# Windowed attention with relative position bias and top-two expert routing

A Trainium2 kernel in raw Bass, and a series of changes to it. Each change is traced through the code, then its result is given.

The kernel first builds a relative position bias: TensorE spreads window coordinates, VectorE turns them into one-hot rows, and matmuls gather table rows into PSUM groups that `bias_of` copies into `bias`. Sixteen tiles of 128 tokens then pass through a software pipeline of `slot_` steps, in which TensorE, ScalarE, VectorE and Pool each work on tiles of different age for normalisation, attention, output projection and gating. Meanwhile the sync queue streams expert weights through `raw1` and `raw2`, and ScalarE and Pool split them into high and low parts. Token rows are scattered to `routed` in DRAM, 37 expert blocks are processed, and the gated results are added back. All ordering between engines and DMAs comes from explicit semaphores.

## The inputs

The reference program's inputs, by name, type and shape:

~~~text
x: float32 [8, 192, 16, 16]
L0_conv_Wq: float32 [192, 192]
L0_conv_Wk: float32 [192, 192]
L0_conv_Wv: float32 [192, 192]
L0_conv_Wo_w: float32 [192, 192]
L0_conv_Wo_b: float32 [192]
L0_conv_rel_pos_bias: float32 [12, 225]
L0_conv_rel_coords: int32 [64, 64]
L0_ffn_gate_w: float32 [192, 6]
L0_ffn_gate_b: float32 [6]
L0_ffn_w1: float32 [6, 192, 768]
L0_ffn_b1: float32 [6, 768]
L0_ffn_w2: float32 [6, 768, 192]
L0_ffn_b2: float32 [6, 192]
~~~

## The kernel

This version passes the check below. Parts that the changes do not touch are left out, as marked.

~~~python
import concourse.bass as bass
from concourse import mybir
from contextlib import ExitStack
import numpy as np
B, C, IMG = 8, 192, 16
WIN = 8
L = WIN * WIN
NH, HD = 12, 16
P = 128
N = B * IMG * IMG
NT = N // P
CH = C // 2
PAIRS = CH // (2 * HD)
E, F = 6, 768
FT = F // P
NREL = (2 * WIN - 1) ** 2
CAP = N + P
PADROW = E * CAP
NBLK = (2 * N + E * (P - 1)) // P
ROW = C + 2
SKIP = 1 << 20
EP = 8
PART = 3
REST = C - P
NCH = 2 * E
EARLY = [("rest", 0), ("down", 0), ("rest", 1), ("down", 1), ("rest", 2), ("down", 2), ("rest", 3), ("down", 3),
         ("rest", 4), ("rest", 5)]
NEARLY = len(EARLY)
DOWN0 = 4
NPART = 2 * E + NCH
HW_F = F // 2
RC = 512
NSTEP = L * L // RC
MS = RC // L
GM = 14
NGRP = -(-L // GM)
NLOAD = 9
_at = {}
_n = 0
for _name, _w in (("ident", P), ("before", P), ("parity", 2), ("experts", 2 * E), ("region", E),
                  ("relrow", 2)):
    _at[_name] = (_n, _n + _w)
    _n += _w
NCONST = _n
def constants():
    c = np.zeros((P, NCONST), np.float32)
    p = np.arange(P)
    def put(name, v):
        a, b = _at[name]
        c[:, a:b] = v
# ... lines 51 to 53 left out
    put("experts", np.tile(np.arange(E), 2)[None, :])
# ... lines 55 to 61 left out
def program(nc, x, wqT, wkT, wvT, woT, wo_b, relT, coords, gate_w, gate_b, w1, b1, w2, b2,
# ... lines 63 to 65 left out
    ALU, ACT, AX = mybir.AluOpType, mybir.ActivationFunctionType, mybir.AxisListType
    NEG = -3.0e38
    routed = nc.dram_tensor("routed", [PADROW + P, ROW], f32, kind="Internal").ap()
    made = nc.dram_tensor("made", [2 * N, C], f32, kind="Internal").ap()
    with ExitStack() as ctx:
        def sb(name, shape, dt=f32):
            return ctx.enter_context(nc.sbuf_tensor(name, shape, dt))
        def sem(name):
            return ctx.enter_context(nc.semaphore(name))
        cst = sb("cst", [P, NCONST])
        places = sb("places", [P, 2 * NT + 1], i32)
        wq, wk, wv = (sb(n, [CH, 2, C]) for n in ("wq", "wk", "wv"))
        wo = sb("wo", [CH + 1, 2, C])
        gw = sb("gw", [CH + 1, 2, EP])
        w1h, w1m, w1l = (sb(n, [P, E, F], f32r) for n in ("w1h", "w1m", "w1l"))
        w1e = sb("w1e", [REST + 2, E, F], f32r)
        w2s = sb("w2s", [P, E * FT, 2 * C], f32r)
        b2all = sb("b2all", [P, E * C])
        raw1 = [sb(f"raw1_{n}", [P, F]) for n in range(2)]
        raw2 = [sb(f"raw2_{n}", [P, FT // 2, C]) for n in range(2)]
        bias = sb("bias", [P, PART, NH, L], bf16)
        eye = sb("eye", [P, P], bf16)
        ones = sb("ones", [P, P], bf16)
        earlier = sb("earlier", [P, P], bf16)
        arena = sb("arena", [P, 4 * RC])
        c_block = arena[0:1, 3 * RC:3 * RC + NBLK * E].rearrange("p (a b) -> p a b", a=NBLK)
        c_upto = arena[0:1, 3 * RC + NBLK * E:3 * RC + NBLK * E + E * E].rearrange("p (a b) -> p a b", a=E)
        c_row = arena[0:1, 3 * RC + (NBLK + E) * E:3 * RC + (NBLK + E) * E + NBLK]
        c_all = arena[0:1, 3 * RC:3 * RC + (NBLK + E) * E + NBLK]
        split = sb("split", [P, 4 * RC], f32r)
        hTh = split[:, 0:F].rearrange("p (f t) -> p f t", f=FT)
        hTl = split[:, F:2 * F].rearrange("p (f t) -> p f t", f=FT)
        ytok = sb("ytok", [P, NT, C])
        b1raw = b2all[0:E, 0:F]
        b1parts = [w1l[0:E, E - 1 - k, :] for k in range(2)]
        xin = sb("xin", [CH, 2, P])
        xpad = sb("xpad", [P, ROW])
        xn = xpad[:, 0:C]
        xnT = sb("xnT", [CH, 2, P])
        qT = sb("qT", [CH, 2, P])
        kbd = sb("kbd", [CH, 2, 2, 2, L])
# ... lines 107 to 152 left out
        bank = [ctx.enter_context(nc.psum_tensor(f"bank{n}", [P, 512], f32)) for n in range(4)]
        up_ps = ctx.enter_context(nc.psum_tensor("up_ps", [P, 4, 512], f32))
        s_ps = up_ps[:, 0:3, 0:2 * P]
        bank7 = up_ps[:, 3, :]
        def banks_pT(t):
            a, b = (up_ps[:, 0, :], up_ps[:, 1, :]) if t.last() else (bank7, bank[3])
            return a[:, 0:3 * P], b[:, 0:3 * P]
        def gathered(m):
            g = m // GM
            at = up_ps[:, g, :] if g < 4 else bank[1][:, :]
            return at[:, m % GM * 3 * NH:(m % GM + 1) * 3 * NH]
        def bank_y(par):
            return bank[1 + 2 * par]
        def bank_o(t):
            return up_ps[:, 2, :] if t.last() else bank[1]
        ident = cst[:, slice(*_at["ident"])]
        before = cst[:, slice(*_at["before"])]
        parity = cst[:, slice(*_at["parity"])]
        experts = cst[:, slice(*_at["experts"])].rearrange("p (k e) -> p k e", k=2)
        region = cst[:, slice(*_at["region"])]
        relrow = cst[:, slice(*_at["relrow"])]
        s_const, s_bload = sem("s_const"), sem("s_bload")
        s_crd = sem("s_crd")
        s_xin = sem("s_xin")
        s_raw1 = [sem("s_raw10"), sem("s_raw11")]
        s_raw2 = [sem("s_raw20"), sem("s_raw21")]
        s_set, s_rel, s_apart = sem("s_set"), sem("s_rel"), sem("s_apart")
        s_parts, s_rows = sem("s_parts"), sem("s_rows")
        s_cast, p_crd, p_bc, s_hot, p_gat, s_bias = (sem(n) for n in ("s_cast", "p_crd", "p_bc", "s_hot", "p_gat", "s_bias"))
        s_hi, s_lo = sem("s_hi"), sem("s_lo")
        (p_x, p_xn, p_qk, p_v, p_s, p_pT, p_o, p_oT, p_y, p_xl, p_gate, p_pos) = (
            sem(n) for n in ("p_x", "p_xn", "p_qk", "p_v", "p_s", "p_pT", "p_o", "p_oT", "p_y", "p_xl", "p_gate", "p_pos"))
        a_qk, a_exp, a_pT, a_xn, a_xl, a_row, a_o, a_v = (
            sem(n) for n in ("a_qk", "a_exp", "a_pT", "a_xn", "a_xl", "a_row", "a_o", "a_v"))
        v_max, v_sub, v_x, v_mv, v_xn, v_inv, v_o = (
            sem(n) for n in ("v_max", "v_sub", "v_x", "v_mv", "v_xn", "v_inv", "v_o"))
        v_top, v_topi, v_pick, v_cnt, v_gap = (sem(n) for n in ("v_top", "v_topi", "v_pick", "v_cnt", "v_gap"))
        v_y, v_st2, v_mv2, v_xl, v_sp, v_slot, v_seen = (
            sem(n) for n in ("v_y", "v_st2", "v_mv2", "v_xl", "v_sp", "v_slot", "v_seen"))
        g_ve, g_rs, g_ve2, g_rs2, g_dst = (sem(n) for n in ("g_ve", "g_rs", "g_ve2", "g_rs2", "g_dst"))
        s_scat = [sem("s_scat0"), sem("s_scat1")]
        p_tot, v_tab, v_gate, a_gate, s_pad = (sem(n) for n in ("p_tot", "v_tab", "v_gate", "a_gate", "s_pad"))
        s_rowin = [sem("s_rowin0"), sem("s_rowin1")]
        p_bx, p_up, p_hT, p_dn = (sem(n) for n in ("p_bx", "p_up", "p_hT", "p_dn"))
        a_hi, a_gelu, a_ylow = (sem(n) for n in ("a_hi", "a_gelu", "a_ylow"))
        v_lo, v_bxh, v_bx, v_ring, v_yrow = (sem(n) for n in ("v_lo", "v_bxh", "v_bx", "v_ring", "v_yrow"))
        s_b2, g_b2 = sem("s_b2"), sem("g_b2")
        s_made = [sem("s_made0"), sem("s_made1")]
        s_back = [sem(f"s_back{n}") for n in range(B)]
        s_table = sem("s_table")
        v_z1, v_z, p_z, a_z = (sem(n) for n in ("v_z1", "v_z", "p_z", "a_z"))
        s_out = sem("s_out")
        FIRST, LAST = -2, NT + 2
        LOOP_A = 2
        class Tile:
            def __init__(self, i, d):
                self.n, self.par, self.fixed = 2 * i + d, d % 2, isinstance(i, int)
                self.pair = i + d // 2
            def there(self, ahead=0):
                return not self.fixed or 0 <= self.n + ahead < NT
            def last(self):
                return self.fixed and self.n == NT - 1
            def after(self, k):
                return not self.fixed or self.n >= k
        def wait_apart(eng, semaphore, value):
            eng.wait_ge(semaphore, value)
            eng.sem_inc(s_apart, 1)
        def windows(ap):
            return ap.rearrange("p (i w j) -> p w i j", i=WIN, w=2)
        def windowed(ap):
            return ap.rearrange("p (w i j) -> p w i j", w=2, i=WIN)
# ... lines 224 to 228 left out
        def pad_rows(eng, first):
            eng.wait_ge(g_dst, 3)
            eng.wait_ge(v_tab, 2)
            for e in range(first, E, 2):
                at = eng.value_load(pad_i[0:1, e:e + 1], min_val=e * CAP, max_val=e * CAP + N)
                eng.dma_start(routed[bass.ds(at, P), :], xpad[:, :]).then_inc(s_pad, 16)
        @block.sync
        def _(sp):
            def load_x(t):
                if not t.there():
                    return
                if t.after(1):
                    sp.wait_ge(p_x, t.n)
                sp.dma_start(xin[:, :, :], x_v[bass.ds(t.pair, 1), :, :, t.par * P:(t.par + 1) * P]
                             .rearrange("b p k n -> (b p) k n")).then_inc(s_xin, 16)
            def load_first(e):
                sp.dma_start(raw1[0][:, :], w1[bass.ds(e, 1), 0:P, :].rearrange("a p f -> (a p) f")).then_inc(s_raw1[0], 16)
            def load_rest(e):
                for n in range(2):
                    sp.dma_start(raw1[e % 2][n * REST:(n + 1) * REST, :], w1[e, P:C, :]).then_inc(s_raw1[e % 2], 16)
            def load_down(c, par):
                sp.dma_start(raw2[par][:, :, :], w2_v[bass.ds(c, 1), :, :, :].rearrange("a p f n -> (a p) f n")).then_inc(s_raw2[par], 16)
            def load_early(n):
                kind, m = EARLY[n]
                if m >= 2:
                    sp.wait_ge(s_lo, EARLY.index((kind, m - 2)) + 1)
                if kind == "rest":
                    load_rest(m)
                else:
                    load_down(m, m % 2)
# ... lines 259 to 267 left out
            sp.dma_start(places[:, :], place_d).then_inc(s_bload, 16)
            for n in range(4):
                load_early(n)
            load_x(Tile(0, 1))
            for n in range(4, 8):
                load_early(n)
            load_x(Tile(0, 2))
            for n in range(8, NEARLY):
                load_early(n)
            sp.wait_ge(s_lo, EARLY.index(("rest", 4)) + 1)
            load_first(0)
            def slot_(i, r):
                load_x(Tile(i, r + 3))
                if r == 0 and (not isinstance(i, int) or DOWN0 + i < NCH):
                    if isinstance(i, int) and i == 0:
                        sp.wait_ge(s_lo, EARLY.index(("down", 2)) + 1)
                    elif isinstance(i, int) and i >= E + 1:
                        sp.wait_ge(s_lo, NEARLY + 2 * E + i - E)
                    else:
                        sp.wait_ge(s_lo, NEARLY + 2 * i)
                    load_down(DOWN0 + i, 0)
                if r == 1 and (not isinstance(i, int) or i + 1 < E):
                    sp.wait_ge(s_lo, NEARLY + 2 * i + 1)
                    load_first(i + 1)
            for s in range(0, 2 * LOOP_A):
                slot_(s // 2, s % 2)
            sp.wait_ge(s_parts, 2)
            for k in range(2):
                sp.dma_start(w1e[REST + k:REST + k + 1, :, :].bitcast(f32),
                             b1parts[k].bitcast(f32)).then_inc(s_rows, 16)
            with sp.Fori(LOOP_A, E - 1) as i:
                slot_(i, 0)
                slot_(i, 1)
            for s in range(2 * E - 2, LAST):
                slot_(s // 2, s % 2)
            sp.dma_start(b2all[:, :], b2.rearrange("e c -> (e c)").partition_broadcast(P)).then_inc(s_b2, 16)
            sp.wait_ge(s_bias, NGRP)
            sp.dma_start(c_all, table_d).then_inc(s_table, 16)
            pad_rows(sp, 0)
            sp.dma_start(routed[PADROW:PADROW + P, :], xpad[:, :]).then_inc(s_pad, 16)
            for n in range(2):
                sp.wait_ge(s_scat[n], 32 * (NT // 2))
            sp.wait_ge(s_pad, 16 * (E + 1))
            sp.wait_ge(v_tab, 12)
            def load_rows(b, par):
                if not isinstance(b, int) or b >= 2:
                    sp.wait_ge(v_ring, b - 1)
                at = sp.value_load(off_i[0:1, bass.ds(b, 1)], min_val=0, max_val=PADROW)
                sp.dma_start(rowin[par][:, :], routed[bass.ds(at, P), :]).then_inc(s_rowin[par], 16)
            load_rows(0, 0)
            load_rows(1, 1)
# ... lines 319 to 332 left out
        def _(pool):
            def rstd_of(t, ready, mv_, veps_, rstd_, g_v, g_r, eps):
                if not t.there():
                    return
                wait_apart(pool, ready, t.n + 1)
                pool.tensor_scalar(veps_[:, :], mv_[:, 1:2], eps, None, ALU.add).then_inc(g_v, 1)
                pool.wait_ge(g_v, t.n + 1)
                pool.tensor_tensor(rstd_[:, :], veps_[:, :], half_neg[:, :], ALU.pow).then_inc(g_r, 1)
            def first_lo(e):
                pool.tensor_tensor(w1l[:, bass.ds(e, 1), :].rearrange("p a f -> p (a f)"), raw1[0][:, :],
                                   w1h[:, bass.ds(e, 1), :].rearrange("p a f -> p (a f)").bitcast(f32),
                                   ALU.subtract).then_inc(s_lo, 1)
            def rest_lo(e):
                pool.tensor_tensor(w1e[0:REST, e, :], raw1[e % 2][0:REST, :], w1m[0:REST, e, :].bitcast(f32),
                                   ALU.subtract).then_inc(s_lo, 1)
            def down_lo(c, par):
                pool.tensor_tensor(w2s[:, bass.ds(c * (FT // 2), FT // 2), C:2 * C], raw2[par][:, :, :],
                                   w2s[:, bass.ds(c * (FT // 2), FT // 2), 0:C].bitcast(f32), ALU.subtract).then_inc(s_lo, 1)
            def early_lo(n):
                pool.wait_ge(s_hi, n + 1)
                kind, m = EARLY[n]
                if kind == "rest":
                    rest_lo(m)
                else:
                    down_lo(m, m % 2)
            def slot_(i, r):
                rstd_of(Tile(i, r - 2), v_mv2, mv2, veps2, rstd2, g_ve2, g_rs2, 1e-5)
                t = Tile(i, r - 3)
                if t.there():
                    pool.wait_ge(a_row, t.n + 1)
                    wait_apart(pool, v_slot, t.n + 1)
                    for k in range(2):
                        pool.indirect_dma_start(
                            out=routed[:, :], out_offset=bass.IndirectOffsetOnAxis(ap=slot[t.par][:, k:k + 1], axis=0),
                            in_=row[t.par][k][:, :], in_offset=None).then_inc(s_scat[t.par], 16)
                rstd_of(Tile(i, r + 2), v_mv, mv, veps, rstd, g_ve, g_rs, 1e-6)
                if r == 1 and (not isinstance(i, int) or 0 <= i < E):
                    pool.wait_ge(s_hi, NEARLY + 2 * i + 1)
                    first_lo(i)
                if r == 0 and (not isinstance(i, int) or 1 <= i and DOWN0 + i <= NCH):
                    pool.wait_ge(s_hi, NEARLY + (2 * i if not isinstance(i, int) or i <= E else E + i))
                    down_lo(DOWN0 - 1 + i, 0)
# ... lines 375 to 381 left out
            for s in range(0, 2 * LOOP_A):
                slot_(s // 2, s % 2)
            pool.wait_ge(s_rows, 16 * 2)
            with pool.Fori(LOOP_A, E) as i:
                slot_(i, 0)
                slot_(i, 1)
            for s in range(2 * E, NT):
                slot_(s // 2, s % 2)
            pool.wait_ge(p_xn, NT)
            pool.memset(xpad[:, :], 0.0).then_inc(g_dst, 1)
            pool.wait_ge(g_dst, 1)
            pool.tensor_copy(xpad[:, C:C + 1].bitcast(i32), places[:, 2 * NT:2 * NT + 1]).then_inc(g_dst, 2)
            for s in range(NT, LAST + 1):
                slot_(s // 2, s % 2)
# ... lines 396 to 398 left out
            def add_b2(b, par):
                e = pool.value_load(exp_i[0:1, bass.ds(b, 1)], min_val=0, max_val=E - 1)
                pool.wait_ge(a_ylow, b + 1)
                pool.tensor_tensor(ylow[par][:, :], ylow[par][:, :], b2all[:, bass.ds(e * C, C)], ALU.add).then_inc(g_b2, 1)
            def store_rows(b, par):
                add_b2(b, par)
                wait_apart(pool, v_yrow, b + 1)
                pool.indirect_dma_start(
                    out=made[:, :], out_offset=bass.IndirectOffsetOnAxis(ap=dest[par][:, :], axis=0),
                    in_=yrow[par][:, 0:C], in_offset=None, bounds_check=bound, oob_is_err=False).then_inc(s_made[par], 16)
            with pool.Fori(0, NBLK // 2) as i:
                store_rows(2 * i, 0)
                store_rows(2 * i + 1, 1)
            if NBLK % 2:
                store_rows(NBLK - 1, 0)
        @block.scalar
        def _(act):
            act.dma_start(cst[:, :], const_d).then_inc(s_const, 16)
            for k, a in enumerate((0, NREL - P)):
                act.dma_start(relraw[:, k, :], relT[a:a + P, :]).then_inc(s_const, 16)
            def xn_flip(t):
                act.wait_ge(p_xn, t.n + 1)
                if t.after(1):
                    act.wait_ge(p_v, t.n)
                for k in range(2):
                    ins = act.activation(windowed(xnT[:, k, :]), windows(bank[0][0:CH, k * P:(k + 1) * P]), ACT.Copy)
                ins.then_inc(a_xn, 1)
            def turned(t):
                act.wait_ge(p_pT, t.n + 1)
                if t.after(1):
                    act.wait_ge(p_o, t.n)
                act.activation(pT[:, 0:3, :], banks_pT(t)[0].rearrange("p (a b) -> p a b", a=3), ACT.Copy).then_inc(a_pT, 1)
                act.activation(pT[:, 3:6, :], banks_pT(t)[1].rearrange("p (a b) -> p a b", a=3), ACT.Copy).then_inc(a_pT, 1)
            def exponentials(t):
                act.wait_ge(v_sub, t.n + 1)
                act.activation(prob[t.par], prob[t.par], ACT.Exp).then_inc(a_exp, 1)
# ... lines 435 to 445 left out
            def xl_flip(t):
                act.wait_ge(p_xl, t.n + 1)
                if t.after(1):
                    act.wait_ge(p_gate, t.n)
                act.activation(xlT[0:CH, :, :], bank7[0:CH, 0:2 * P].rearrange("p (k n) -> p k n", k=2),
                               ACT.Copy).then_inc(a_xl, 1)
            def o_flip(t):
                act.wait_ge(p_oT, t.n + 1)
                if t.after(1):
                    act.wait_ge(p_y, t.n)
                for k in range(2):
                    ins = act.activation(windows(oT[0:CH, k, :]), windowed(bank_o(t)[0:CH, k * P:(k + 1) * P]), ACT.Copy)
                ins.then_inc(a_o, 1)
            def values(t):
                act.wait_ge(p_v, t.n + 1)
                if t.after(2):
                    act.wait_ge(p_o, t.n - 1)
                for h in range(2):
                    for w in range(2):
                        ins = act.activation(
                            vbd[t.par][h * L:(h + 1) * L, w, :, h, 0:HD],
                            bank[3][w * L:(w + 1) * L, 0:C].rearrange("p (j h d) -> p j h d", h=2, d=HD)[:, :, h, :], ACT.Copy)
                ins.then_inc(a_v, 1)
            def second_row(t):
                if t.after(2):
                    act.wait_ge(s_scat[t.par], 32 * t.pair)
                act.wait_ge(v_xl, t.n + 1)
                act.activation(row[t.par][1][:, 0:C], row[t.par][0][:, 0:C], ACT.Copy).then_inc(a_row, 1)
            def slot_(i, r):
                new, soon, now, last, old = (Tile(i, r + d) for d in (2, 1, 0, -1, -2))
                if last.there():
                    turned(last)
                if now.there():
                    exponentials(now)
                if soon.there():
                    projected(soon)
                if old.there():
                    xl_flip(old)
                if last.there():
                    o_flip(last)
                if soon.there():
                    values(soon)
                if old.there():
                    second_row(old)
                if new.there():
                    xn_flip(new)
                if r == 0 and (not isinstance(i, int) or 0 <= i < E):
                    act.wait_ge(s_raw1[0], 16 * E + 16 * (i + 1))
                    act.activation(w1h[:, bass.ds(i, 1), :].rearrange("p a f -> p (a f)"), raw1[0][:, :],
                                   ACT.Copy).then_inc(s_hi, 1)
                if r == 1 and (not isinstance(i, int) or 0 <= i and DOWN0 + i < NCH):
                    act.wait_ge(s_raw2[0], 16 * DOWN0 // 2 + 16 * (i + 1))
                    down_hi(DOWN0 + i, 0)
            def down_hi(c, par):
                act.activation(w2s[:, bass.ds(c * (FT // 2), FT // 2), 0:C], raw2[par][:, :, :], ACT.Copy).then_inc(s_hi, 1)
            def early_hi(n):
                kind, m = EARLY[n]
                if kind == "rest":
                    act.wait_ge(s_raw1[m % 2], 32 * (m // 2 + 1))
                    act.activation(w1m[:, m, :], raw1[m % 2][:, :], ACT.Copy).then_inc(s_hi, 1)
                else:
                    act.wait_ge(s_raw2[m % 2], 16 * (m // 2 + 1))
                    down_hi(m, m % 2)
            for n in range(3):
                early_hi(n)
            xn_flip(Tile(0, 0))
            for n in range(3, 8):
                early_hi(n)
            slot_(-1, 1)
            for n in range(8, NEARLY):
                early_hi(n)
            for s in range(0, 2 * LOOP_A):
                slot_(s // 2, s % 2)
            with act.Fori(LOOP_A, E) as i:
                slot_(i, 0)
                slot_(i, 1)
            for s in range(2 * E, LAST):
                slot_(s // 2, s % 2)
            pad_rows(act, 1)
            act.wait_ge(v_gap, NT)
            act.activation(gates[:, 1, :], gtmp[:, :], ACT.Exp).then_inc(a_gate, 1)
            def gelu(b):
                act.wait_ge(p_up, b + 1)
                if not isinstance(b, int) or b >= 1:
                    act.wait_ge(p_hT, b)
                act.activation(hid.rearrange("p (n c) -> p n c", n=2), up_ps[:, 0:2, 0:HW_F], ACT.Gelu).then_inc(a_gelu, 1)
            def hi(b):
                act.wait_ge(p_hT, b + 1)
                if not isinstance(b, int) or b >= 1:
                    act.wait_ge(p_dn, b)
                for n in range(2):
                    act.activation(hTh[:, 3 * n:3 * n + 3, :], up_ps[:, 2 + n, 0:3 * P].rearrange("p (a b) -> p a b", a=3),
                                   ACT.Copy).then_inc(a_hi, 1)
            def ylow_(b, par):
                act.wait_ge(p_dn, b + 1)
                if not isinstance(b, int) or b >= 2:
                    act.wait_ge(v_yrow, b - 1)
                act.activation(ylow[par][:, :], bank_y(par)[:, C:2 * C], ACT.Copy).then_inc(a_ylow, 1)
            def blk(b, par):
                hi(b)
                if not isinstance(b, int) or b + 1 < NBLK:
                    gelu(b + 1)
                ylow_(b, par)
# ... lines 549 to 556 left out
            for b in range(B):
                act.wait_ge(p_z, 2 * b + 2)
                act.activation(oc[b], bank[2 + b % 2][0:CH, :].rearrange("p (k n) -> p k n", k=2),
                               ACT.Copy).then_inc(a_z, 1)
        @block.vector
        def _(dve):
# ... lines 563 to 572 left out
            dve.wait_ge(s_crd, 16)
            dve.tensor_copy(crdf[:, :], crdi[:, :]).then_inc(s_cast, 1)
            dve.wait_ge(s_const, 16 * 3)
            dve.tensor_copy(eye[:, :], ident)
            dve.tensor_scalar(seen[:, :], experts[:, 0, :], float(CAP // P), None, ALU.mult)
            dve.tensor_copy(rel3[:, :, :, 0], relraw[:, :, :]).then_inc(s_rel, 1)
            dve.wait_ge(p_crd, 1)
            dve.tensor_copy(crdc[:, :], bank[2][0:L, 0:L]).then_inc(s_cast, 1)
            dve.tensor_copy(earlier[:, :], before)
            dve.wait_ge(s_set, 1)
            for n in range(2):
                for h in range(2):
                    ins = dve.memset(vbd[n][h * L:(h + 1) * L, :, :, h, HD], 1.0)
            ins.then_inc(s_set, 1)
            def rel_part(k):
                of = relrest[k - 2] if k >= 2 else relraw
                dve.wait_ge(s_rel, 2 * k - 1)
                dve.tensor_tensor(relrest[k - 1][:, :, :], of[:, :, :], rel3[:, :, :, k - 1], ALU.subtract).then_inc(s_rel, 1)
                dve.wait_ge(s_rel, 2 * k)
                dve.tensor_copy(rel3[:, :, :, k], relrest[k - 1][:, :, :]).then_inc(s_rel, 1)
            rel_part(1)
            rel_part(2)
            def one_hots(n):
                dve.wait_ge(p_bc, n + 1)
                for k in range(2):
                    ins = dve.tensor_scalar(hot[k][:, n * MS:(n + 1) * MS, :].rearrange("p m l -> p (m l)"),
                                            bank[2 + n % 2][:, :], relrow[:, k:k + 1], None, ALU.is_equal)
                ins.then_inc(s_hot, 1)
            def bias_of(g):
                a, b = g * GM, min(L, (g + 1) * GM)
                at = up_ps[:, g, :] if g < 4 else bank[1][:, :]
                dve.wait_ge(p_gat, g + 1)
                dve.tensor_copy(bias[:, :, :, a:b], at[:, 0:(b - a) * PART * NH]
                                .rearrange("p (m h t) -> p t h m", h=NH, t=PART)).then_inc(s_bias, 1)
            def x_in(t):
                dve.wait_ge(p_x, t.n + 1)
                dve.tensor_copy(ytok[:, bass.ds(t.n, 1), :].rearrange("p a c -> p (a c)"), bank[0][:, 0:C])
                if t.after(1):
                    wait_apart(dve, v_mv, t.n)
                dve.bn_stats(st[:, :], bank[0][:, 0:C]).then_inc(v_x, 1)
                if t.after(1):
                    dve.wait_ge(g_ve, t.n)
                    dve.wait_ge(v_xn, t.n)
                wait_apart(dve, v_x, t.n + 1)
                dve.bn_aggr(mv[:, :], st[:, :]).then_inc(v_mv, 1)
            def x_normed(t):
                dve.wait_ge(g_rs, t.n + 1)
                if t.after(1):
                    dve.wait_ge(p_xn, t.n)
                dve.tensor_scalar(xn[:, :], bank[0][:, 0:C], mv[:, 0:1], rstd[:, 0:1],
                                  ALU.subtract, ALU.mult).then_inc(v_xn, 1)
# ... lines 624 to 635 left out
            def rows_of(t):
                dve.wait_ge(g_rs2, t.n + 1)
                if t.after(2):
                    dve.wait_ge(s_scat[t.par], 32 * t.pair)
                dve.tensor_scalar(row[t.par][0][:, 0:C], ytok[:, bass.ds(t.n, 1), :].rearrange("p a c -> p (a c)"),
                                  mv2[:, 0:1], rstd2[:, 0:1], ALU.subtract, ALU.mult).then_inc(v_xl, 1)
            def weighed(t):
# ... lines 643 to 645 left out
                o3 = bank_o(t)[:, 0:NH * (HD + 1)].rearrange("p (h d) -> p h d", h=NH)
                dve.reciprocal(inv[:, :], o3[:, :, HD]).then_inc(v_inv, 1)
                dve.wait_ge(v_inv, t.n + 1)
                if t.after(1):
                    dve.wait_ge(p_oT, t.n)
                dve.tensor_tensor(osb[:, :].rearrange("p (h d) -> p h d", h=NH), o3[:, :, 0:HD],
                                  inv[:, :].unsqueeze(2).to_broadcast([P, NH, HD]), ALU.mult).then_inc(v_o, 1)
            def places_of(t):
                for k in range(2):
                    dve.tensor_copy(row[t.par][k][:, C:C + 1].bitcast(i32), places[:, bass.ds(2 * t.n + k, 1)])
            def choose(t):
# ... lines 657 to 666 left out
                dve.tensor_tensor(pick[t.par][:, :, :], experts, topi[:, 0:2].unsqueeze(2).to_broadcast([P, 2, E]),
                                  ALU.is_equal).then_inc(v_pick, 1)
                dve.wait_ge(v_pick, t.n + 1)
                if t.after(2):
# ... lines 671 to 674 left out
            def residual(t):
                dve.wait_ge(p_y, t.n + 1)
                yt = ytok[:, bass.ds(t.n, 1), :].rearrange("p a c -> p (a c)")
                dve.tensor_tensor(yt, bank_o(t)[:, 0:C], yt, ALU.add).then_inc(v_y, 1)
# ... lines 679 to 690 left out
            def moments(t):
# ... lines 692 to 699 left out
                dve.bn_aggr(mv2[:, :], st2[:, :]).then_inc(v_mv2, 1)
            def slot_(i, r):
                new, now, last, old = Tile(i, r + 2), Tile(i, r), Tile(i, r - 1), Tile(i, r - 2)
                if now.there():
                    soft(now)
                if old.there():
                    rows_of(old)
                if new.there():
                    x_in(new)
                if last.there():
                    weighed(last)
                if new.there():
                    x_normed(new)
                if old.there():
                    places_of(old)
                    choose(old)
                if last.there():
                    residual(last)
                if old.there():
                    places_found(old)
                if last.there():
                    moments(last)
            for n in range(NSTEP):
                one_hots(n)
                if n == 1:
                    x_in(Tile(0, 0))
                if n == 4:
                    x_normed(Tile(0, 0))
            for g in range(NGRP):
                bias_of(g)
            x_in(Tile(0, 1))
            x_normed(Tile(0, 1))
            slot_(0, 0)
            dve.wait_ge(s_bload, 16 * NLOAD)
            dve.tensor_copy(b1parts[0], b1raw).then_inc(s_parts, 1)
            slot_(0, 1)
            dve.wait_ge(s_parts, 1)
            dve.tensor_tensor(b1parts[1], b1raw, b1parts[0].bitcast(f32), ALU.subtract).then_inc(s_parts, 1)
            for s in range(2, 2 * LOOP_A):
                slot_(s // 2, s % 2)
            with dve.Fori(LOOP_A, NCH // 2) as i:
                slot_(i, 0)
                slot_(i, 1)
            for s in range(NCH, LAST + 1):
                slot_(s // 2, s % 2)
            step = [0]
            def then(ins):
                step[0] += 1
                ins.then_inc(v_tab, 1)
                dve.wait_ge(v_tab, step[0])
            dve.wait_ge(s_table, 16)
            dve.wait_ge(p_tot, 1)
            dve.tensor_copy(pad_i[:, :], bank[0][0:1, 0:E])
            then(dve.scalar_tensor_tensor(out=tot_f[:, :], in0=bank[0][0:1, 0:E], scalar=float(P - 1), in1=region[0:1, :],
                                          op0=ALU.add, op1=ALU.subtract))
# ... lines 755 to 778 left out
            def x_parts(b, par):
# ... lines 780 to 784 left out
                dve.tensor_copy(xe[0:REST, :], rest)
                dve.tensor_copy(xm[0:REST, :], rest).then_inc(v_bxh, 1)
                dve.tensor_copy(ring[:, bass.ds(b, 1)], rowin[par][:, C:C + 1].bitcast(i32)).then_inc(v_ring, 1)
                dve.wait_ge(v_bxh, b + 1)
                dve.tensor_tensor(xl, first, xh.bitcast(f32), ALU.subtract)
                dve.tensor_tensor(xm[REST:P, :], rest, xm[0:REST, :].bitcast(f32), ALU.subtract).then_inc(v_bx, 1)
            def lo(b):
                for n in range(2):
                    dve.wait_ge(a_hi, 2 * b + n + 1)
                    dve.tensor_tensor(hTl[:, 3 * n:3 * n + 3, :], up_ps[:, 2 + n, 0:3 * P].rearrange("p (a b) -> p a b", a=3),
                                      hTh[:, 3 * n:3 * n + 3, :].bitcast(f32), ALU.subtract).then_inc(v_lo, 1)
# ... lines 796 to 804 left out
            def blk(b, par, turn):
                lo(b)
                if not isinstance(b, int) or b + 2 < NBLK:
                    x_parts(b + 2, par)
                if not isinstance(b, int) or b >= 1:
                    y_out(b - 1, 1 - par, turn)
# ... lines 811 to 830 left out
            dve.wait_ge(v_gate, 2)
            for t in range(0, NT, 2):
                for k in range(2):
                    gated(t, k)
                    gated(t + 1, k)
        @block.tensor
        def _(pe):
            def mm(o, a, b_, start=True, stop=True):
                return pe.matmul(o, a, b_, start=start, stop=stop)
            def spread(n):
                if n >= 2:
                    pe.wait_ge(s_hot, n - 1)
                for q in range(MS):
                    ins = mm(bank[2 + n % 2][:, q * L:(q + 1) * L],
                             eye[0:L, n * MS + q:n * MS + q + 1].to_broadcast([L, P]), crdc[:, :])
                ins.then_inc(p_bc, 1)
            def gather(n):
                pe.wait_ge(s_hot, n + 1)
                for m in range(n * MS, (n + 1) * MS):
                    for k in range(2):
                        for w in range(2):
                            ins = mm(gathered(m)[w * L:(w + 1) * L, :], hot[k][:, m, :],
                                     rel3[:, k, :, :].rearrange("p h t -> p (h t)"), start=k == 0, stop=k == 1)
                    if m % GM == GM - 1 or m == L - 1:
                        ins.then_inc(p_gat, 1)
            def x_turn(t):
                pe.wait_ge(s_xin, 16 * (t.n + 1))
# ... lines 858 to 862 left out
            def xn_turn(t):
                pe.wait_ge(v_xn, t.n + 1)
                pe.wait_ge(v_x, t.n + 1)
                for k in range(2):
                    ins = pe.transpose(bank[0][0:CH, k * P:(k + 1) * P], xn[:, k * CH:(k + 1) * CH], ident)
                ins.then_inc(p_xn, 1)
            def position(t, part):
                if not t.there():
                    return
                if t.fixed and t.n == 0:
                    pe.wait_ge(s_bias, NGRP)
                if t.after(1):
                    pe.wait_ge(v_sub, t.n)
# ... lines 876 to 880 left out
            def exponentials(t):
                pe.wait_ge(a_exp, t.n + 1)
                if t.last():
                    pe.wait_ge(v_sub, NT)
                if t.after(1) and not t.last():
                    pe.wait_ge(a_pT, 2 * t.n)
# ... lines 887 to 930 left out
                    pe.wait_ge(v_sp, t.n)
                for k in range(2):
                    ins = pe.transpose(bank7[0:CH, k * P:(k + 1) * P], row[t.par][0][:, k * CH:(k + 1) * CH], ident)
                ins.then_inc(p_xl, 1)
            def values(t):
                if t.after(2):
                    pe.wait_ge(a_pT, 2 * t.n - 2)
                elif t.n == 1:
                    pe.wait_ge(a_v, 1)
                for k in range(2):
                    ins = mm(bank[3][:, 0:C], xnT[:, k, :], wv[:, k, :], start=k == 0, stop=k == 1)
                ins.then_inc(p_v, 1)
            def o_turn(t):
                pe.wait_ge(v_o, t.n + 1)
                for k in range(2):
                    ins = pe.transpose(bank_o(t)[0:CH, k * P:(k + 1) * P], osb[:, k * CH:(k + 1) * CH], ident)
                ins.then_inc(p_oT, 1)
            def gate(t):
                pe.wait_ge(a_xl, t.n + 1)
                for k in range(2):
                    ins = mm(bank7[:, 0:EP], xlT[0:CH + k, k, :], gw[0:CH + k, k, :], start=k == 0, stop=k == 1)
                ins.then_inc(p_gate, 1)
            def y_of(t):
                pe.wait_ge(a_o, t.n + 1)
                for k in range(2):
                    ins = mm(bank_o(t)[:, 0:C], oT[0:CH + k, k, :], wo[0:CH + k, k, :], start=k == 0, stop=k == 1)
                ins.then_inc(p_y, 1)
            def count(t):
                pe.wait_ge(v_cnt, t.n + 1)
                if t.after(1):
                    pe.wait_ge(v_seen, t.n)
                mm(bank7[:, 0:E], earlier[:, :], cnt[t.par][:, :], stop=False)
                mm(bank7[:, 0:E], ones[:, :], seen[:, :], start=False).then_inc(p_pos, 1)
            def slot_(i, r):
                new, soon, now, last, old = (Tile(i, r + d) for d in (2, 1, 0, -1, -2))
                if now.there():
                    scores(now)
                if last.there() and not last.last():
                    exponentials(last)
                if new.there():
                    x_turn(new)
                if soon.there():
                    project(soon)
                if last.there():
                    weigh(last)
                if old.there():
                    xl_turn(old)
                if soon.there():
                    values(soon)
                if last.there():
                    o_turn(last)
                position(soon, range(1))
                if old.there():
                    gate(old)
                position(soon, range(1, 2))
                if last.there():
                    y_of(last)
                position(soon, range(2, PAIRS))
                if new.there():
                    xn_turn(new)
                if now.last():
                    exponentials(now)
                if old.there():
                    count(old)
            pe.wait_ge(s_const, 16 * 3)
            pe.wait_ge(s_cast, 1)
            pe.transpose(bank[2][0:L, 0:L], crdf[:, :], ident[0:L, 0:L]).then_inc(p_crd, 1)
            pe.wait_ge(s_cast, 2)
            spread(0)
            spread(1)
            x_turn(Tile(0, 0))
            spread(2)
            pe.wait_ge(s_rel, 5)
            pe.wait_ge(s_set, 2)
            for n in range(NSTEP):
                gather(n)
                if n + 3 < NSTEP:
                    spread(n + 3)
                if n == 3:
                    xn_turn(Tile(0, 0))
            pe.wait_ge(s_hot, NSTEP)
            pe.wait_ge(s_bload, 16 * NLOAD)
            slot_(-1, 1)
            for s in range(0, LAST):
                slot_(s // 2, s % 2)
            pe.wait_ge(v_seen, NT)
            mm(bank[0][:, 0:E], ones[:, :], seen[:, :]).then_inc(p_tot, 1)
            def expert(b):
                return pe.value_load(exp_i[0:1, bass.ds(b, 1)], min_val=0, max_val=E - 1)
            def rows_in(b, par, done):
                pe.wait_ge(s_rowin[par], done)
                if not isinstance(b, int) or b >= 1:
                    pe.wait_ge(v_bx, b)
                pe.transpose(bank[0][:, 0:P], rowin[par][:, 0:P], ident)
                ins = pe.transpose(bank[0][0:REST, P:2 * P], rowin[par][:, P:C], ident)
                ins.then_inc(p_bx, 1)
            def up(b, e):
# ... lines 1028 to 1056 left out
            pe.wait_ge(s_lo, NPART)
            pe.wait_ge(s_rows, 16 * 2)
            e_now = expert(0)
            rows_in(0, 0, 16)
# ... lines 1061 to 1084 left out
_OUT = ((B, C, IMG, IMG), "float32")
def kernel(x, L0_conv_Wq, L0_conv_Wk, L0_conv_Wv, L0_conv_Wo_w, L0_conv_Wo_b, L0_conv_rel_pos_bias,
# ... lines 1087 to 1098 left out
    args = [nc.dram_tensor(n, a.shape, mybir.dt.from_np(a.dtype), kind="ExternalInput").ap() for n, a in arrays.items()]
    args.append(nc.dram_tensor("out_0", _OUT[0], mybir.dt.from_np(np.dtype(_OUT[1])), kind="ExternalOutput").ap())
# ... lines 1101 to 1104 left out
~~~

## The check

Each version is built for the chip and then run in the instruction-level simulator with its race detector on. The run must end, and the outputs must be finite and agree with the reference within bounds. A version can fail by a data race (a PSUM bank conflict among them), a semaphore race, a deadlock, NaN or inf, wrong values, a read of memory that it has not written, or a refusal by the build. The simulator fills memory that was never written with NaN and refuses most reads of bytes that still belong to an earlier tile.

## Change 1, to the kernel above

~~~diff
--- before.py
+++ after.py
@@ -602,8 +602,8 @@
                 a, b = g * GM, min(L, (g + 1) * GM)
                 at = up_ps[:, g, :] if g < 4 else bank[1][:, :]
                 dve.wait_ge(p_gat, g + 1)
-                dve.tensor_copy(bias[:, :, :, a:b], at[:, 0:(b - a) * PART * NH]
-                                .rearrange("p (m h t) -> p t h m", h=NH, t=PART)).then_inc(s_bias, 1)
+                dve.tensor_copy(bias[:, :, :, a:b].rearrange("p t h m -> p m h t"),
+                                at[:, 0:(b - a) * PART * NH].rearrange("p (m h t) -> p m h t", h=NH, t=PART)).then_inc(s_bias, 1)
             def x_in(t):
                 dve.wait_ge(p_x, t.n + 1)
                 dve.tensor_copy(ytok[:, bass.ds(t.n, 1), :].rearrange("p a c -> p (a c)"), bank[0][:, 0:C])
~~~

The copy in `bias_of` now walks the PSUM group in its stored m, h, t order and applies the permutation to the `bias` destination instead of to the source. Two things are to be checked: whether every element of `at` lands at the same `bias` position as before, the short last group included, and whether the rearranged `bias[:, :, :, a:b]` view is a legal output access pattern for `dve.tensor_copy`.

`gathered(m)` gives each m 36 columns from `m % GM * 3 * NH`, and the moving operand is `rel3` flattened as `p (h t)`. Element (m, h, t) of a group therefore sits at column 36m + 3h + t. The source view splits the columns in that order, and the destination view lists `bias[:, t, h, a + m]` under the same letters. Groups 0 to 3 have extents 14, 12, 3 over 504 columns. Group 4 has a = 56 and b = 64, so eight m over 288 columns, and `b - a` cuts both views alike. Every element lands at its own (t, h, m).

A row of `bias` holds 3 × 12 × 64 = 2304 bf16 elements. The output steps are 1 for m, 64 for h and 768 for t, and the last element reached is 2303. The partition stays dim 0 and later dims step only inside the row, as the Trainium skill's SBUF page requires. Whole-element offsets keep the alignment. No address repeats and the source is PSUM, so the walking order cannot alter what is stored.

Verdict: it passes the check.

Result: the version passed the check.

## Change 2, to the kernel above

This one passes the check and is taken as given; a later change starts from it.

~~~diff
--- before.py
+++ after.py
@@ -178,7 +178,7 @@
         s_raw2 = [sem("s_raw20"), sem("s_raw21")]
         s_set, s_rel, s_apart = sem("s_set"), sem("s_rel"), sem("s_apart")
         s_parts, s_rows = sem("s_parts"), sem("s_rows")
-        s_cast, p_crd, p_bc, s_hot, p_gat, s_bias = (sem(n) for n in ("s_cast", "p_crd", "p_bc", "s_hot", "p_gat", "s_bias"))
+        s_cast, p_crd, p_bc, a_bc, s_hot, p_gat, s_bias = (sem(n) for n in ("s_cast", "p_crd", "p_bc", "a_bc", "s_hot", "p_gat", "s_bias"))
         s_hi, s_lo = sem("s_hi"), sem("s_lo")
         (p_x, p_xn, p_qk, p_v, p_s, p_pT, p_o, p_oT, p_y, p_xl, p_gate, p_pos) = (
             sem(n) for n in ("p_x", "p_xn", "p_qk", "p_v", "p_s", "p_pT", "p_o", "p_oT", "p_y", "p_xl", "p_gate", "p_pos"))
@@ -203,7 +203,7 @@
         v_z1, v_z, p_z, a_z = (sem(n) for n in ("v_z1", "v_z", "p_z", "a_z"))
         s_out = sem("s_out")
         FIRST, LAST = -2, NT + 2
-        LOOP_A = 2
+        LOOP_A, LOOP_B = 2, NT // 2 - 1
         class Tile:
             def __init__(self, i, d):
                 self.n, self.par, self.fixed = 2 * i + d, d % 2, isinstance(i, int)
~~~

## Change 3, to the kernel above

~~~diff
--- before.py
+++ after.py
@@ -33,7 +33,8 @@
 NSTEP = L * L // RC
 MS = RC // L
 GM = 14
-NGRP = -(-L // GM)
+MP = L // 2
+NGRP = -(-MP // GM)
 NLOAD = 9
 _at = {}
 _n = 0
~~~

The change introduces `MP = L // 2` and computes the group count `NGRP` from `MP` instead of from `L`. Two things are to be checked: whether the `bias_of` calls over `range(NGRP)` write every column of `bias` that is read later, and whether the waits for `s_bias` to reach `NGRP` still cover every group that `gather` leaves in `up_ps` and `bank[1]`.

`MP` is 32, so `NGRP` becomes the ceiling of 32 / 14, which is 3. `bias_of(g)` writes columns a = 14g up to b = `min(L, (g + 1) * GM)`, so g = 0, 1, 2 write columns 0 to 41. `bias` is declared `[P, PART, NH, L]` with L = 64, and no other printed line writes it before `position` reads it. Columns 42 to 63 stay unwritten for all three parts and twelve heads.

`gather` still walks m from 0 to 63 and posts `p_gat` at m = 13, 27, 41, 55 and 63, five times. Groups 3 and 4 lie in `up_ps[:, 3, :]` and `bank[1]`, and VectorE never waits for `p_gat` of 4 or 5. The third copy raises `s_bias` to 3.

For tile 0, `position` stands behind `pe.wait_ge(s_bias, NGRP)`, which 3 now satisfies. The scores it serves, `s_ps`, span 3 × 256 columns, twelve heads by 64 keys, so all 64 columns of `bias` are needed. TensorE goes on to read `bias` with 22 columns per head never written. On a chip, stale bytes would enter the scores.

Verdict: it reads memory that it has not written, or goes out of bounds.

Result: the version read memory that it had not written, or went out of bounds.

~~~text
RuntimeError: Attempt to read data for sbuf tensor bias (id: 23) accessed memory that's partially uninitialized
~~~

## Change 4, on top of change 2

This one passes the check and is taken as given; a later change starts from it.

~~~diff
--- before.py
+++ after.py
@@ -88,6 +88,7 @@
         ones = sb("ones", [P, P], bf16)
         earlier = sb("earlier", [P, P], bf16)
         arena = sb("arena", [P, 4 * RC])
+        crdb = arena[:, :].bitcast(bf16)[:, 0:L * L]
         c_block = arena[0:1, 3 * RC:3 * RC + NBLK * E].rearrange("p (a b) -> p a b", a=NBLK)
         c_upto = arena[0:1, 3 * RC + NBLK * E:3 * RC + NBLK * E + E * E].rearrange("p (a b) -> p a b", a=E)
         c_row = arena[0:1, 3 * RC + (NBLK + E) * E:3 * RC + (NBLK + E) * E + NBLK]
@@ -274,6 +275,10 @@
             load_x(Tile(0, 2))
             for n in range(8, NEARLY):
                 load_early(n)
+            sp.wait_ge(s_parts, 2)
+            for k in range(2):
+                sp.dma_start(w1e[REST + k:REST + k + 1, :, :].bitcast(f32),
+                             b1parts[k].bitcast(f32)).then_inc(s_rows, 16)
             sp.wait_ge(s_lo, EARLY.index(("rest", 4)) + 1)
             load_first(0)
             def slot_(i, r):
@@ -291,10 +296,6 @@
                     load_first(i + 1)
             for s in range(0, 2 * LOOP_A):
                 slot_(s // 2, s % 2)
-            sp.wait_ge(s_parts, 2)
-            for k in range(2):
-                sp.dma_start(w1e[REST + k:REST + k + 1, :, :].bitcast(f32),
-                             b1parts[k].bitcast(f32)).then_inc(s_rows, 16)
             with sp.Fori(LOOP_A, E - 1) as i:
                 slot_(i, 0)
                 slot_(i, 1)
@@ -416,6 +417,9 @@
             act.dma_start(cst[:, :], const_d).then_inc(s_const, 16)
             for k, a in enumerate((0, NREL - P)):
                 act.dma_start(relraw[:, k, :], relT[a:a + P, :]).then_inc(s_const, 16)
+            def spread(n):
+                act.wait_ge(p_bc, n + 1)
+                act.activation(crdb[:, n * RC:(n + 1) * RC], bank[2 + n % 2][:, :], ACT.Copy).then_inc(a_bc, 1)
             def xn_flip(t):
                 act.wait_ge(p_xn, t.n + 1)
                 if t.after(1):
@@ -461,10 +465,9 @@
                 if t.after(2):
                     act.wait_ge(p_o, t.n - 1)
                 for h in range(2):
-                    for w in range(2):
-                        ins = act.activation(
-                            vbd[t.par][h * L:(h + 1) * L, w, :, h, 0:HD],
-                            bank[3][w * L:(w + 1) * L, 0:C].rearrange("p (j h d) -> p j h d", h=2, d=HD)[:, :, h, :], ACT.Copy)
+                    half = slice(h * L, (h + 1) * L)
+                    ins = act.activation(vbd[t.par][half, :, :, h, 0:HD],
+                                         bank[3][half, 0:C].rearrange("p (w j d) -> p w j d", w=2, d=HD), ACT.Copy)
                 ins.then_inc(a_v, 1)
             def second_row(t):
                 if t.after(2):
@@ -506,10 +509,13 @@
                 else:
                     act.wait_ge(s_raw2[m % 2], 16 * (m // 2 + 1))
                     down_hi(m, m % 2)
-            for n in range(3):
-                early_hi(n)
-            xn_flip(Tile(0, 0))
-            for n in range(3, 8):
+            for n in range(NSTEP):
+                spread(n)
+                if n == 5:
+                    xn_flip(Tile(0, 0))
+                if n >= 3:
+                    early_hi(n - 3)
+            for n in range(5, 8):
                 early_hi(n)
             slot_(-1, 1)
             for n in range(8, NEARLY):
@@ -593,10 +599,10 @@
             rel_part(1)
             rel_part(2)
             def one_hots(n):
-                dve.wait_ge(p_bc, n + 1)
+                dve.wait_ge(a_bc, n + 1)
                 for k in range(2):
                     ins = dve.tensor_scalar(hot[k][:, n * MS:(n + 1) * MS, :].rearrange("p m l -> p (m l)"),
-                                            bank[2 + n % 2][:, :], relrow[:, k:k + 1], None, ALU.is_equal)
+                                            crdb[:, n * RC:(n + 1) * RC], relrow[:, k:k + 1], None, ALU.is_equal)
                 ins.then_inc(s_hot, 1)
             def bias_of(g):
                 a, b = g * GM, min(L, (g + 1) * GM)
@@ -725,17 +731,17 @@
                     x_in(Tile(0, 0))
                 if n == 4:
                     x_normed(Tile(0, 0))
-            for g in range(NGRP):
+            x_in(Tile(0, 1))
+            for g in range(2):
                 bias_of(g)
-            x_in(Tile(0, 1))
             x_normed(Tile(0, 1))
-            slot_(0, 0)
+            for g in range(2, NGRP):
+                bias_of(g)
             dve.wait_ge(s_bload, 16 * NLOAD)
             dve.tensor_copy(b1parts[0], b1raw).then_inc(s_parts, 1)
-            slot_(0, 1)
             dve.wait_ge(s_parts, 1)
             dve.tensor_tensor(b1parts[1], b1raw, b1parts[0].bitcast(f32), ALU.subtract).then_inc(s_parts, 1)
-            for s in range(2, 2 * LOOP_A):
+            for s in range(0, 2 * LOOP_A):
                 slot_(s // 2, s % 2)
             with dve.Fori(LOOP_A, NCH // 2) as i:
                 slot_(i, 0)
@@ -839,7 +845,7 @@
                 return pe.matmul(o, a, b_, start=start, stop=stop)
             def spread(n):
                 if n >= 2:
-                    pe.wait_ge(s_hot, n - 1)
+                    pe.wait_ge(a_bc, n - 1)
                 for q in range(MS):
                     ins = mm(bank[2 + n % 2][:, q * L:(q + 1) * L],
                              eye[0:L, n * MS + q:n * MS + q + 1].to_broadcast([L, P]), crdc[:, :])
@@ -937,8 +943,12 @@
                     pe.wait_ge(a_pT, 2 * t.n - 2)
                 elif t.n == 1:
                     pe.wait_ge(a_v, 1)
-                for k in range(2):
-                    ins = mm(bank[3][:, 0:C], xnT[:, k, :], wv[:, k, :], start=k == 0, stop=k == 1)
+                for w in range(2):
+                    for k in range(2):
+                        for h in range(2):
+                            ins = mm(bank[3][h * L:(h + 1) * L, w * CH:(w + 1) * CH], xnT[:, k, w * L:(w + 1) * L],
+                                     wv[:, k, :].rearrange("p (j h d) -> p h j d", h=2, d=HD)[:, h, :, :],
+                                     start=k == 0, stop=k == 1)
                 ins.then_inc(p_v, 1)
             def o_turn(t):
                 pe.wait_ge(v_o, t.n + 1)
@@ -1008,10 +1018,15 @@
                     spread(n + 3)
                 if n == 3:
                     xn_turn(Tile(0, 0))
-            pe.wait_ge(s_hot, NSTEP)
+            pe.wait_ge(a_bc, NSTEP)
             pe.wait_ge(s_bload, 16 * NLOAD)
             slot_(-1, 1)
-            for s in range(0, LAST):
+            for s in range(0, 2 * LOOP_A):
+                slot_(s // 2, s % 2)
+            with pe.Fori(LOOP_A, LOOP_B) as i:
+                slot_(i, 0)
+                slot_(i, 1)
+            for s in range(2 * LOOP_B, LAST):
                 slot_(s // 2, s % 2)
             pe.wait_ge(v_seen, NT)
             mm(bank[0][:, 0:E], ones[:, :], seen[:, :]).then_inc(p_tot, 1)
~~~

## Change 5, to the kernel above

~~~diff
--- before.py
+++ after.py
@@ -274,6 +274,10 @@
             load_x(Tile(0, 2))
             for n in range(8, NEARLY):
                 load_early(n)
+            sp.wait_ge(s_parts, 2)
+            for k in range(2):
+                sp.dma_start(w1e[REST + k:REST + k + 1, :, :].bitcast(f32),
+                             b1parts[k].bitcast(f32)).then_inc(s_rows, 16)
             sp.wait_ge(s_lo, EARLY.index(("rest", 4)) + 1)
             load_first(0)
             def slot_(i, r):
@@ -291,10 +295,6 @@
                     load_first(i + 1)
             for s in range(0, 2 * LOOP_A):
                 slot_(s // 2, s % 2)
-            sp.wait_ge(s_parts, 2)
-            for k in range(2):
-                sp.dma_start(w1e[REST + k:REST + k + 1, :, :].bitcast(f32),
-                             b1parts[k].bitcast(f32)).then_inc(s_rows, 16)
             with sp.Fori(LOOP_A, E - 1) as i:
                 slot_(i, 0)
                 slot_(i, 1)
@@ -729,13 +729,11 @@
                 bias_of(g)
             x_in(Tile(0, 1))
             x_normed(Tile(0, 1))
-            slot_(0, 0)
             dve.wait_ge(s_bload, 16 * NLOAD)
             dve.tensor_copy(b1parts[0], b1raw).then_inc(s_parts, 1)
-            slot_(0, 1)
             dve.wait_ge(s_parts, 1)
             dve.tensor_tensor(b1parts[1], b1raw, b1parts[0].bitcast(f32), ALU.subtract).then_inc(s_parts, 1)
-            for s in range(2, 2 * LOOP_A):
+            for s in range(0, 2 * LOOP_A):
                 slot_(s // 2, s % 2)
             with dve.Fori(LOOP_A, NCH // 2) as i:
                 slot_(i, 0)
~~~

The change computes both `b1parts` on VectorE before `slot_(0, 0)` and issues the sync engine's copies of them into `w1e` before `load_first(0)`. Two things are to be checked: whether `s_parts` can reach 2 without VectorE needing a load that sync issues after that wait, and whether the `w1l` rows behind `b1parts` are left alone from their writes until `s_rows` reports both copies done.

Sync reaches `sp.wait_ge(s_parts, 2)` only after `load_x(Tile(0, 2))`, which waits for `p_x` of 2. TensorE's second `x_turn` stands in `slot_(-1, 1)`, behind every `gather`, `xn_turn(Tile(0, 0))` and its own wait for `s_bload` of 144. So `p_x`, `p_gat`, `p_xn` and `s_bload` no longer hang on sync. `x_normed(Tile(0, 1))` wants `g_rs` of 2, for which `rstd_of` needs `v_mv` of 2 from `x_in(Tile(0, 1))`. Sync's later loads begin with `load_first(0)`, down chunks from 4 and x tiles from 3. ScalarE first takes them in `slot_(0, 0)` and `slot_(0, 1)`, Pool and TensorE in `slot_(0, 1)`. VectorE forms both parts without them.

`b1parts` are `w1l[0:E, 5, :]` and `w1l[0:E, 4, :]`. The second part waits for `s_parts` of 1 before it reads the first. The other printed writer is `first_lo(e)`. Pool runs e = 0 and 1 ahead of `pool.wait_ge(s_rows, 16 * 2)`, and e = 4 and 5 inside the loop behind it. Two copies add 16 each, so 32 means both landed, as the Trainium skill's DMA page states.

Verdict: it passes the check.

Result: the version passed the check.

## Change 6, on top of change 4

~~~diff
--- before.py
+++ after.py
@@ -608,8 +608,8 @@
                 a, b = g * GM, min(L, (g + 1) * GM)
                 at = up_ps[:, g, :] if g < 4 else bank[1][:, :]
                 dve.wait_ge(p_gat, g + 1)
-                dve.tensor_copy(bias[:, :, :, a:b], at[:, 0:(b - a) * PART * NH]
-                                .rearrange("p (m h t) -> p t h m", h=NH, t=PART)).then_inc(s_bias, 1)
+                dve.tensor_copy(bias[:, :, :, a:b].rearrange("p t h m -> p m h t"),
+                                at[:, 0:(b - a) * PART * NH].rearrange("p (m h t) -> p m h t", h=NH, t=PART)).then_inc(s_bias, 1)
             def x_in(t):
                 dve.wait_ge(p_x, t.n + 1)
                 dve.tensor_copy(ytok[:, bass.ds(t.n, 1), :].rearrange("p a c -> p (a c)"), bank[0][:, 0:C])
~~~

The `bias_of` copy now reads its PSUM group in stored m, h, t order and writes through a permuted view of `bias`, where it formerly permuted the source. Two things are to be checked: whether source and destination views pair the same m, h and t for every group, and whether `s_bias` at `NGRP` still means all of `bias` is written and each group read before `position` proceeds.

`gathered(m)` starts m at column `m % GM * 3 * NH`, and `rel3` enters flattened as `p (h t)`, so a group holds value (m, h, t) at column 36m + 3h + t. The source view splits 504 columns into 14, 12, 3 for groups 0 to 3, and 288 into 8, 12, 3 for group 4. The destination slice has axes t, h, m and is listed as m, h, t with the same extents, so the value goes to element 768t + 64h + a + m. Each letter meets itself, and the steps 1, 64 and 768 stay inside the 2304-element row.

The ranges 0–13, 14–27, 28–41, 42–55 and 56–63 cover 64 columns once. VectorE calls `bias_of` for g = 0 and 1, then `x_normed(Tile(0, 1))`, then g = 2 to 4. Each call waits for `p_gat` of g + 1 and posts `s_bias` from the single copy that reads the group and writes `bias`. The Trainium skill's PSUM page says such an increment fires on completion. Tile 0's `pe.wait_ge(s_bias, NGRP)` asks for five, so all five groups are read and all columns written when `position` proceeds.

Verdict: it passes the check.

Result: the version passed the check.
